# A change to a kernel

A Trainium2 kernel in raw Bass. Each change is traced through the code before it is run; then its result is given, and at the end why.

## The inputs

From the reference program:

~~~python
kernel_name = 'mk_gnn_resnorm_d4_gnn_r32_d0b686'
~~~

The reference program's inputs, by name, type and shape:

~~~text
x: float32 [3125, 256]
src: int32 [50000]
dst: int32 [50000]
edge_attr_3: float32 [50000, 3]
edge_weight: float32 [50000]
L0_gnn_weight: float32 [512, 256]
L0_gnn_bias: float32 [256]
L1_gnn_W: float32 [256, 256]
L1_gnn_a_src: float32 [8, 32]
L1_gnn_a_dst: float32 [8, 32]
L1_gnn_edge_W: float32 [256, 3]
L1_gnn_edge_b: float32 [256]
L1_gnn_bias: float32 [256]
L2_gnn_W_gcn: float32 [256, 64]
L2_gnn_b_gcn: float32 [64]
L2_gnn_g0: float32 [64]
L2_gnn_beta0: float32 [64]
L2_gnn_W1: float32 [64, 256]
L2_gnn_a_src1: float32 [4, 64]
L2_gnn_a_dst1: float32 [4, 64]
L2_gnn_b1: float32 [256]
L2_gnn_g1: float32 [256]
L2_gnn_beta1: float32 [256]
L2_gnn_W2: float32 [256, 256]
L2_gnn_a_src2: float32 [4, 64]
L2_gnn_a_dst2: float32 [4, 64]
L2_gnn_b2: float32 [256]
L2_gnn_g2: float32 [256]
L2_gnn_beta2: float32 [256]
L3_gnn_l0_w1: float32 [256, 256]
L3_gnn_l0_b1: float32 [256]
L3_gnn_l0_g1: float32 [256]
L3_gnn_l0_be1: float32 [256]
L3_gnn_l0_w2: float32 [256, 256]
L3_gnn_l0_b2: float32 [256]
L3_gnn_l0_g2: float32 [256]
L3_gnn_l0_be2: float32 [256]
L3_gnn_l1_w1: float32 [256, 256]
L3_gnn_l1_b1: float32 [256]
L3_gnn_l1_g1: float32 [256]
L3_gnn_l1_be1: float32 [256]
L3_gnn_l1_w2: float32 [256, 256]
L3_gnn_l1_b2: float32 [256]
L3_gnn_l1_g2: float32 [256]
L3_gnn_l1_be2: float32 [256]
L3_gnn_l2_w1: float32 [256, 256]
L3_gnn_l2_b1: float32 [256]
L3_gnn_l2_g1: float32 [256]
L3_gnn_l2_be1: float32 [256]
L3_gnn_l2_w2: float32 [256, 256]
L3_gnn_l2_b2: float32 [256]
~~~

## The kernel

This version passes the check below. Parts that the changes do not touch are left out, as marked.

~~~python
from contextlib import ExitStack
import concourse.bass as bass
from concourse import mybir
P = 128
N = 3125
NT = 25
NP = NT * P
E = 50000
ET = 392
EB, EQ = 4, 98
S = ET + NT - 1
SB, SQ = 4, 104
UN, HU = 16, 8
AU = 32
# ... lines 15 to 18 left out
CARRY = NC * CW - ET + 1
# ... lines 20 to 22 left out
HOLD, GRP = 8, 5
# ... lines 24 to 29 left out
GW = 272
# ... lines 31 to 38 left out
QU = 4
AK = 2 * 32 + 3 * 4
# ... lines 41 to 49 left out
AX = mybir.AxisListType
# ... lines 51 to 55 left out
def build(nc, a):
    with ExitStack() as ctx:
        def sb(name, shape, dt=F32):
            return ctx.enter_context(nc.sbuf_tensor(name, shape, dt))
        def sem(name):
            return ctx.enter_context(nc.semaphore(name))
        def dram(name, shape, dt=F32):
            return nc.dram_tensor(name, shape, dt).ap()
# ... lines 64 to 72 left out
        alpha = score_sb[:, NT * GW:NT * GW + S * 8].rearrange("p (s h) -> p s h", s=S)
# ... lines 74 to 92 left out
        iota_p = sb("iota_p", [P, 1])
        iota_m = sb("iota_m", [P, 1])
        ident = sb("ident", [P, P])
        before = sb("before", [P, P])
        ones = sb("ones", [P, P])
# ... lines 98 to 116 left out
        flat_s = shared_sb[:, 0:UN * GW]
        flat_o = onehot[:, :, :].rearrange("p u w -> p (u w)")
        attr_c = flat_s[0:AK, 0:QU * P].bitcast(BF16).rearrange("p (h k e) -> p h k e", h=2, k=QU)
        lo_hot = flat_s[:, 512:512 + UN * NT].rearrange("p (u t) -> p u t", u=UN)
        MIX1, MIX2 = NT + D // 8 + 1, NT + 3
        mixed1 = shared_sb[:, 6656:6656 + 2 * QU * 8 * MIX1].rearrange("p (r u h w) -> p r u h w", r=2, u=QU, h=8)
# ... lines 123 to 129 stand in the diff
        flat_h = score_sb[:, 0:NT * GW]
        wide = flat_a[:, 16 * GW:16 * GW + UN * P].bitcast(BF16).rearrange("p (q n e) -> p q n e", q=UN // QU, n=2)
        src_b = flat_a[:, 0:152].bitcast(BF16)[:, 0:3 * 4 * NT].rearrange("p (m h t) -> p m h t", m=3, h=4)
# ... lines 133 to 154 left out
        hot_t0 = flat_o[:, 0:1024].rearrange("p (h e) -> p h e", h=2)
# ... lines 156 to 179 left out
        ring = {"gcn": shared_sb[:, 0:HOLD * GRP * CW // 2].bitcast(BF16).rearrange("p (r c w) -> p r c w", r=HOLD, c=GRP),
# ... lines 181 to 196 left out
        ps = ctx.enter_context(nc.psum_tensor("ps", [P, 8, 512], F32))
        table = [dram(f"table{k}", (NP, D)) for k in range(3)]
        t_adj = dram("t_adj", (ACELLS, 1), BF16)
        t_key = dram("t_key", (S, P))
# ... lines 201 to 212 stand in the diff
        step_mm = sem("step_mm")
        step_acc = sem("step_acc")
        w_ready = sem("w_ready")
        dv = sem("dv")
        moved = [sem(f"moved{k}") for k in range(NACC)]
        attr_in = [sem(f"attr_in{h}") for h in range(2)]
        key_in = [sem(f"key_in{h}") for h in range(2)]
        adj_in = [sem(f"adj_in{r}") for r in range(HOLD)]
        adj_used = sem("adj_used")
        def runs(end, *names):
            return [(n + end, c) for n, c in names]
        def by_layer(name, *counts):
            return [(f"{name}{k}", c) for k, c in enumerate(counts)]
        turns = [(n, NT) for n in ("x2", "gcnt", "gatt1", "gatt2", "l2r", "x3", "gint0", "gint1")]
        dense = ("gcn", "gin0", "gin1", "gin2")
        parts = [(f"{c}{n}", 1 if c else (5 if n == "gcn" else NT)) for n in dense for c in ("", "c")]
        products = [(n, NT) for n in ("gcn", "gat1", "gat2", "gin_last")]
        gin = [(n, 2 * len(NODE_CHUNKS)) for n in ("gin_mm1_0", "gin_mm2_0", "gin_mm1_1", "gin_mm2_1", "gin_mm1_2")]
        norms = [(n, 1) for n in ("gcn", "gat1", "gat2", "gin0a", "gin0b", "gin1a", "gin1b", "gin2a")]
        rooted = [("ln0", NG)] + [(n, 1) for n in ("deg", "ln1", "bn_gcn", "bn_gat1", "bn_gat2", "ln2", "bn_gin0a", "bn_gin0b",
                                   "bn_gin1a", "bn_gin1b", "bn_gin2a", "ln3")]
        shared = [runs("_tp", *turns), runs("_ev", *turns), runs("_mm", *products), runs("_ev", *products),
                  gin, runs("_ev", *gin), [("var_" + n, c) for n, c in rooted], [("std_" + n, c) for n, c in rooted],
                  [("bnsc_" + n, c) for n, c in norms],
                  by_layer("al_t", 8, 4, 4), by_layer("scan_f", 8, 4, 4), by_layer("scan_r", 8, 4, 4), by_layer("peak_t", 8, 4, 4),
                  by_layer("peak_ev", 8, 4, 4), by_layer("ends", 2, 2, 2), by_layer("carried", 2, 2, 2), by_layer("carry_t", 2, 2, 2),
                  by_layer("segs_done", 1, 1, 1), by_layer("lrelu", 1, 1, 1), by_layer("alpha_sub", 1, 1, 1), by_layer("exp", 1, 1, 1),
                  by_layer("scores", 1, 1, 1), by_layer("ln", NG, 1, 1, 1), by_layer("gin_z", 1, 1, 1), by_layer("gin_h", 1, 1),
                  [(f"elu_neg{k}", 2) for k in (1, 2)], [(f"elu_exp{k}", 2) for k in (1, 2)],
                  [(f"{n}{k}", 1) for k in (1, 2) for n in ("gat_in", "self_sub", "gat_out")] + [("elu2", 1)],
                  [("self_w1", 1), ("self_w2", 1)],
# ... lines 244 to 249 stand in the diff
            base, signal = 0, sem("s_" + group[0][0])
            for name, n in group:
                stage[name] = (signal, base)
                base += n
        def done(name):
            if name not in stage:
                stage[name] = (sem("s_" + name), 0)
            return stage[name][0]
        def count(name, n):
            return done(name), stage[name][1] + n
        block = ctx.enter_context(nc.Block())
        IDX = {n: i for i, n in enumerate(ROWS)}
        COL = {n: i for i, n in enumerate(COLS)}
# ... lines 263 to 273 left out
        turn_at = {k: n for n, k in enumerate(turn_order)}
        product_at = {k: n for n, k in enumerate(product_order)}
# ... lines 276 to 287 left out
        def _(sp):
# ... lines 289 to 297 left out
            first = NP - CARRY
# ... lines 299 to 317 left out
            put(t_attr.rearrange("(b q) e -> q b e", b=SB), attr_b.rearrange("p b m e -> p b (m e)"), done("attr_out"))
# ... lines 319 to 323 left out
            def on_each(t, first, n):
                return t[bass.ds(first, n), :].rearrange("s e -> (s e)").unsqueeze(0).to_broadcast([P, n * P])
            sp.wait_ge(*count("key_out", 32))
            with sp.Fori(0, L0IT) as i:
                for q in range(L0N):
                    k, h = L0N * i + q, q % 2
                    sp.wait_ge(*count("key_used", k + 1))
                    sp.sem_inc(done("sp_go"), 1)
                    sp.dma_start(wide_key[:, h, :], on_each(t_key, i * L0U + q * L0H, L0H)).then_inc(key_in[h], 16)
                    sp.wait_ge(*count("l0_hot", k + 1))
                    sp.wait_ge(*count("l0_eq", k + 1))
                    sp.sem_inc(done("sp_go"), 1)
                    sp.dma_start(wide0[:, h, :], on_each(t_drel, i * L0U + q * L0H, L0H)).then_inc(wide0_in[h], 16)
                    sp.dma_start(wide_src[:, h, :], on_each(t_src, i * L0U + q * L0H, L0H)).then_inc(src_in[h], 16)
# ... lines 338 to 340 left out
            for g in range(NG):
# ... lines 342 to 346 left out
                for k in range(NACC):
                    into = flat_a[:, g * GRP * D:(g + 1) * GRP * D] if k == 0 else group_in[g][:, k - 1, :]
                    put(into.rearrange("p (t d) -> p t d", t=GRP), t_neigh[k][g * GRP * P:(g + 1) * GRP * P, :].rearrange("(t p) d -> p t d", p=P),
# ... lines 350 to 372 stand in the diff
                    at = lap * NC * GRP + j
                    if at >= HOLD:
                        sp.wait_ge(adj_used, at - HOLD + 1)
# ... lines 376 to 383 left out
            ring_in("gcn", 0, 0, NC * GRP)
            score_rows(1)
            sp.wait_ge(*count("gcn_mm", NT))
            put(weights[:, 2:4, 0:D], a["L2_gnn_W2"].rearrange("(c p) n -> p c n", p=P), done("ld_gat2"))
            score_rows(2)
            for l in range(3):
# ... lines 390 to 396 left out
                put(weights[:, 0:2, 0:D], a[f"L3_gnn_l{l}_w1"].rearrange("(c p) n -> p c n", p=P), done(f"ld_gin{l}"))
                put(weights[:, 2:4, 0:D], a[f"L3_gnn_l{l}_w2"].rearrange("(c p) n -> p c n", p=P), done(f"ld_gin{l}"))
# ... lines 399 to 405 left out
        def _(pool):
# ... lines 407 to 410 left out
            pool.iota(iota_p[:, :], [[0, 1]], 0, 1, allow_small_or_imprecise_dtypes=True).then_inc(done("iota"), 1)
            pool.memset(ones[:, :], 1.0).then_inc(done("iota"), 1)
            pool.wait_ge(*count("te", 1))
            for b in range(SB):
                at = bass.IndirectOffsetOnAxis(ap=te_i[:, b:b + 1], axis=0)
                pool.indirect_dma_start(key_i[:, b, :], None, a["dst2"], at).then_inc(done("key_rows"), 16)
                pool.indirect_dma_start(srow_i[:, b, :], None, a["src2"], at).then_inc(done("src_rows"), 16)
# ... lines 418 to 424 stand in the diff
                for u in range(L0H):
                    if not first:
                        pool.wait_ge(moved[u], 16 * k)
                    pool.sem_inc(done("l0_prev" if u == L0H - 1 else "pool_go"), 1)
                    pool.indirect_dma_start(t_neigh[u], bass.IndirectOffsetOnAxis(ap=idx_b[:, q * L0H + u:q * L0H + u + 1], axis=0),
                                            msg[:, q * L0H + u, :], None, compute_op=ALU.add).then_inc(moved[u], 16)
            pool.sem_inc(done("l0_prev"), 3)
            pool.wait_ge(*count("zero_tab", 16 * NACC * (NT + 1)))
            l0_scatter(0, 0, first=True)
            with pool.Fori(0, L0IT - 1) as i:
                for q in range(1, L0N + 1):
                    l0_scatter(L0N * i + q, q % L0N)
            for q in range(1, L0N):
                l0_scatter(L0N * (L0IT - 1) + q, q)
# ... lines 439 to 452 stand in the diff
                pool.wait_ge(*count("dst_mm", 3))
                pool.sem_inc(done("pool_go"), 1)
                for j in range(EDGES_T):
                    if j >= NACC:
                        pool.wait_ge(moved[j % NACC], 16 * (L0K + j // NACC))
                    pool.indirect_dma_start(t_adj, bass.IndirectOffsetOnAxis(ap=adj_x[:, j:j + 1], axis=0), counts[:, j:j + 1],
                                            None).then_inc(moved[j % NACC], 16)
            def carry_ends(name, ready):
                pool.wait_ge(*ready)
                for i, n in enumerate(SEQ):
                    if i >= 2:
                        pool.wait_ge(*count("agg_mm_" + name, i - 1))
                    pool.sem_inc(done("pool_go"), 1)
                    for k in range(CT):
                        last = pool.tensor_scalar(ends_at[:, i % 2, k, :], iota[:, :], carry_d[:, n, k:k + 1], None, ALU.is_equal)
# ... lines 468 to 473 stand in the diff
                        pool.wait_ge(idx_ready, (S // HU) * g + 4 * i + h + 1)
                        pool.sem_inc(done("pool_go"), 1)
                        for c in (2 * h, 2 * h + 1):
# ... lines 477 to 482 left out
                            pool.sem_inc(done("pool_go"), 1)
                            for u in range(c * GU, c * GU + GU):
                                pool.indirect_dma_start(slots[:, u, 0:w], None, tab, bass.IndirectOffsetOnAxis(ap=idx_a[:, u:u + 1], axis=0)
                                                        ).then_inc(gath[c] if c < NACC else moved[c - NACC], 16)
            adjacency()
# ... lines 488 to 494 stand in the diff
        @block.tensor
        def _(pe):
            pe.sem_inc(step_mm, AU)
            pe.sem_inc(done("l0_pre"), 2)
            pe.sem_inc(done("enc_free"), 2)
            pe.sem_inc(done("src_mm"), 2)
            pe.sem_inc(done("dst_mm"), 2)
            pe.sem_inc(done("l0_x"), 2)
            tn_regs = [pe.alloc_register(f"pe_tn{u}") for u in range(UN)]
            def tiles_of(first, n):
                pe.load(tn_regs[0:n], tn_i[0:1, bass.ds(first, n)])
# ... lines 506 to 516 left out
            for b in range(EB):
                mm = pe.matmul(ps[:, 0, 0:S], ones[0:EQ, :], mask_t[:, b, :], start=(b == 0), stop=(b == EB - 1))
            for o in range(SB):
                for b in range(EB):
                    mm = pe.matmul(ps[0:SQ, 1, o:o + 1], mask_t[:, b, o * SQ:(o + 1) * SQ], ones[0:EQ, 0:1],
# ... lines 522 to 578 left out
            def first_layer_nodes():
# ... lines 580 to 585 left out
                for g in range(NG + 2):
                    if g < NG:
                        now = range(GRP * g, GRP * g + GRP)
# ... lines 589 to 594 left out
                    if g >= 2:
                        now = range(GRP * (g - 2), GRP * (g - 2) + GRP)
# ... lines 597 to 600 left out
                        for t in now:
# ... lines 602 to 609 left out
            def node_rows(name, chunks, p, w, wait, n):
                pe.wait_ge(*count(wait, n))
                for t in range(NT):
                    if t >= 4:
                        pe.wait_ge(*count(name + "_ev", t - 3))
                    for j, c in enumerate(chunks):
# ... lines 616 to 619 left out
            def look_up(k, H):
                pe.wait_ge(*count(f"scores{k}", 1))
                ahead = 2 if k == 0 else 1
                with pe.Fori(0, S // UN) as i:
                    at = tiles_of(i * UN, UN)
                    for q in range(UN // QU):
                        n = 4 * (S // UN) * k + 4 * i + q
                        if k == 0:
                            pe.wait_ge(attr_in[q % 2], 48 * (2 * i + q // 2 + 1))
                            pe.wait_ge(*count("enc_done", 4 * i + q + 2))
                            for j in range(QU):
# ... lines 631 to 637 stand in the diff
                            if k == 0:
# ... lines 639 to 651 stand in the diff
                                mm = pe.matmul(ps[:, 2 + q % 2, 24 * j:24 * j + 24], hot, dst_b[:, bass.ds(at[q * QU + j], 1), :, :],
                                               start=True, stop=True)
                        mm.then_inc(done("dst_mm"), 1)
                pe.wait_ge(*count("dst_used", 4 * (S // UN) * (k + 1) + 2))
            def max_segments(k, H):
                pe.wait_ge(*count(f"lrelu{k}", 1))
                for h in range(H):
                    if h >= 4:
                        pe.wait_ge(*count(f"scan_f{k}", h - 3))
                    for b in range(SB):
                        mm = pe.transpose(ps[0:SQ, h % 4, b * P:(b + 1) * P], alpha[:, b * SQ:(b + 1) * SQ, h], ident[:, :])
# ... lines 663 to 680 left out
            def add_up(g, w):
                with pe.Fori(0, S // AU) as i:
# ... lines 683 to 791 left out
            for l in range(3):
# ... lines 793 to 800 left out
                pe.wait_ge(*count(f"ld_gin{l}", 32))
                def gin_mm(name, w0, src):
                    n = 0
                    for n0, w in NODE_CHUNKS:
                        for m in range(DC):
                            if n >= 4:
                                pe.wait_ge(*count(name + "_ev", n - 3))
                            for c in range(DC):
                                mm = pe.matmul(ps[:, 4 + n % 4, 0:w], weights[:, w0 + c, m * P:(m + 1) * P], src[:, c, n0:n0 + w],
# ... lines 810 to 818 left out
                else:
                    node_rows("gin_last", (2, 3), P, D, f"gin_z{l}", 1)
        @block.scalar
# ... lines 822 to 827 stand in the diff
                act.wait_ge(key_in[h], 8 * (k - h) + 16)
                act.wait_ge(*count("key_eq", k + 1))
                for j in range(L0H):
                    last = act.activation(key_gap[:, j * P:(j + 1) * P], wide_key[:, h, j * P:(j + 1) * P], ACT.Abs,
                                          bias=adj_nf[:, bass.ds(i * L0U + q * L0H + j, 1)])
# ... lines 833 to 835 left out
                act.activation(key_eq[:, h, :], key_gap, ACT.Relu, bias=ones[:, 0:1], scale=-1.0).then_inc(done("key_eq"), 1)
                act.wait_ge(*count("l0_pre", k + 3))
                act.wait_ge(*count("l0_prev", k + 1))
                act.activation(msg[:, q * L0H:q * L0H + L0H, :].rearrange("p u d -> p (u d)"),
                               ps[:, 4 + 2 * h:6 + 2 * h, :].rearrange("p b d -> p (b d)"), ACT.Copy).then_inc(done("l0_evac"), 1)
            act.sem_inc(done("key_eq"), 1)
# ... lines 842 to 844 left out
            with act.Fori(0, NT) as i:
                act.dma_start(by_source[:, :, bass.ds(i, 1), :].rearrange("p n c w -> p n (c w)"), nothing).then_inc(done("adj_zero"), 16)
# ... lines 847 to 850 left out
            def turned(name, n_tiles, p, c, dst, bank=0):
                for t in range(n_tiles):
                    act.wait_ge(*count(name + "_tp", t + 1))
                    act.activation(dst[0:p, 0:c, t * P:(t + 1) * P], ps[0:p, bank + t % 4, 0:c * P].rearrange("p (c n) -> p c n", c=c),
                                   ACT.Copy).then_inc(done(name + "_ev"), 1)
# ... lines 856 to 859 left out
            def rows_out(name, w, scale=None):
                for t in range(NT):
                    act.wait_ge(*count(name + "_mm", t + 1))
                    act.activation(hrows[:, t, 0:w], ps[:, 4 + t % 4, 0:w], ACT.Copy,
                                   scale=1.0 if scale is None else scale(t)).then_inc(done(name + "_ev"), 1)
            def encoded():
                with act.Fori(0, S // UN) as i:
                    for q in range(UN // QU):
                        n = 4 * i + q
# ... lines 869 to 874 stand in the diff
                        act.wait_ge(*count("dst_used", 4 * i + q + 1))
# ... lines 876 to 890 stand in the diff
            def first_indices(g):
                for h in range(AU // HU):
                    index(g, 0, h)
            def indices(g):
                with act.Fori(1, S // AU) as i:
                    for h in range(AU // HU):
                        index(g, i, h)
            def split(name, n, src, p0, rest, p1, ready):
                for t in range(n + 1):
                    if t < n:
                        act.wait_ge(*ready(t))
                        act.activation(p0(t), src(t), ACT.Copy).then_inc(done("p0_" + name), 1)
                    if t > 0:
                        act.wait_ge(*count("rest_" + name, t))
                        act.activation(p1(t - 1), rest(t - 1), ACT.Copy).then_inc(done("p1_" + name), 1)
            def weights_of(k, H):
                for h in range(H):
                    act.wait_ge(*count(f"peak_t{k}", h + 1))
                    act.activation(peak[:, :, h], ps[:, h % 4, 0:S], ACT.Copy).then_inc(done(f"peak_ev{k}"), 1)
                act.wait_ge(*count(f"alpha_sub{k}", 1))
                act.activation(alpha[:, :, 0:H], alpha[:, :, 0:H], ACT.Exp).then_inc(done(f"exp{k}"), 1)
            def turned_tile(kind, t, dst):
                n = turn_at[kind, t]
                act.wait_ge(*count("node_turn", n + 1))
                act.activation(dst, ps[:, n % 4, 0:D].rearrange("p (c n) -> p c n", c=DC), ACT.Copy).then_inc(done("node_turn_ev"), 1)
            def first_layer_nodes():
                for g in range(NG + 2):
# ... lines 918 to 920 left out
                    if 1 <= g <= NG:
                        now = slice(GRP * (g - 1), GRP * g)
                        act.wait_ge(*count("var_ln0", g))
                        act.activation(small[:, now, 1], small[:, now, 0], ACT.Sqrt).then_inc(done("std_ln0"), 1)
                    if g >= 2:
                        now = range(GRP * (g - 2), GRP * (g - 2) + GRP)
# ... lines 927 to 930 left out
                        for t in now:
                            turned_tile("l1", t, cols[:, :, t * P:(t + 1) * P])
                        for t in now:
                            n = product_at["l1", t]
                            act.wait_ge(*count("node_mm", n + 1))
                            act.activation(hrows[:, t, 0:GW], ps[:, 4 + n % 4, 0:GW], ACT.Copy).then_inc(done("l1_ev"), 1)
# ... lines 937 to 949 left out
            rows_out("gcn", 64, lambda t: deg[:, t, 1:2])
            five = lambda g: slice(GRP * g, GRP * g + GRP)
            split("gcn", 5, lambda g: hrows[:, five(g), 0:64], lambda g: h_gcn[:, five(g), 0, :], lambda g: rest_gcn[:, five(g), :],
# ... lines 953 to 958 left out
            act.activation(cols[0:64, 0, :], cols[0:64, 0, :], ACT.Identity, bias=bnsc[0:64, 0, 1:2],
                           scale=bnsc[0:64, 0, 0:1]).then_inc(done("gat_in1"), 1)
# ... lines 961 to 967 stand in the diff
                act.wait_ge(*count(f"self_sub{k}", 1))
                act.activation(small[:, :, 0:4], small[:, :, 0:4], ACT.Exp).then_inc(done(f"self_w{k}"), 1)
# ... lines 970 to 975 left out
            def biased(name, dst, bias):
                n = 0
                for n0, w in NODE_CHUNKS:
                    for m in range(DC):
                        act.wait_ge(*count(name, n + 1))
                        act.activation(dst[:, m, n0:n0 + w], ps[:, 4 + n % 4, 0:w], ACT.Identity,
                                       bias=vec(bias, m)).then_inc(done(name + "_ev"), 1)
                        n += 1
            def relu_scaled(name, buf, ready):
                act.wait_ge(*count("bnsc_" + name, 1))
                for c in range(DC):
                    last = act.activation(buf[:, c, :], buf[:, c, :], ACT.Relu, bias=bnsc[:, c, 1:2], scale=bnsc[:, c, 0:1])
                last.then_inc(done(ready), 1)
            for l in range(3):
# ... lines 990 to 995 left out
                act.activation(c_gin[:, :, :], ps[:, 0:2, :], ACT.Copy).then_inc(done(f"carry_ev_gin{l}"), 1)
# ... lines 997 to 1008 left out
        def _(dve):
# ... lines 1010 to 1014 left out
            dve.sem_inc(step_acc, RING)
            for name, n in (("src_used", 2), ("dst_used", 2), ("l0_eq", 2), ("l0_msg", 2), ("l0_hot", 2), ("key_used", 2), ("counted", 2)):
                dve.sem_inc(done(name), n)
# ... lines 1018 to 1115 left out
            dve.tensor_scalar(trash_p, iota_p[:, :], float(TRASH), None, ALU.add).then_inc(done("pre"), 1)
            dve.wait_ge(*count("pre", 1))
            def l0_hot(k, h):
                dve.wait_ge(wide0_in[h], 8 * (k - h) + 16)
                dve.wait_ge(*count("l0_x", k + 1))
                dve.tensor_scalar(hot_t0[:, h, :], wide0[:, h, :], iota_p[:, :], None, ALU.is_equal).then_inc(done("l0_hot"), 1)
            def l0_quarter(k, q, last=False):
                h = q % 2
                half = slice(h * L0H, h * L0H + L0H)
                now = bass.ds(k * L0H, L0H)
# ... lines 1126 to 1129 left out
                dve.tensor_tensor(eq[:, half, :], wide_src[:, h, :].rearrange("p (u e) -> p u e", u=L0H),
                                  src_xf[:, now].unsqueeze(2).to_broadcast([P, L0H, P]), ALU.is_equal).then_inc(done("l0_eq"), 1)
# ... lines 1132 to 1141 left out
                dve.tensor_reduce(cnt, v, AX.X, ALU.add).then_inc(done("l0_dv"), 1)
                dve.tensor_scalar(l0d, src_xf[:, now], -1.0, trash_p, ALU.mult, ALU.add).then_inc(done("l0_dv"), 1)
# ... lines 1144 to 1147 left out
                dve.tensor_tensor(idx_b[:, q * L0H:q * L0H + L0H], l0m, src_xf[:, now], ALU.add).then_inc(done("l0_sidx"), 1)
                dve.wait_ge(*count("key_eq", k + 2))
                dve.tensor_reduce(counted_f[:, now], key_eq[:, h, :].rearrange("p (u e) -> p u e", u=L0H), AX.X, ALU.add).then_inc(done("counted"), 1)
# ... lines 1151 to 1172 left out
            def fold(k, H, p, chunks, src_row, dst_row, loaded):
# ... lines 1174 to 1178 left out
                for j, r in enumerate((src_row, dst_row)):
                    link(dve.tensor_tensor(folded[0:p, 0:n, :], w[:, :, 0:D], row(r)[0:p, :].unsqueeze(1).to_broadcast([p, n, D]), ALU.mult))
                    last = dve.tensor_reduce(w[:, :, D + 8 * j:D + 8 * j + H], folded[0:p, 0:n, :].rearrange("p c (h d) -> p c h d", h=H),
                                             AX.X, ALU.add)
# ... lines 1183 to 1185 left out
            def node_scores(k, H, name):
# ... lines 1187 to 1189 left out
                else:
# ... lines 1191 to 1193 left out
                    dve.tensor_copy(src_b[:, 0, :, :], src)
                    link(dve.tensor_copy(dst_b[:, :, 0, :], node_s[:, :, 8:16]))
                    dve.tensor_tensor(src_r, src, src_b[:, 0, :, :], ALU.subtract)
                    link(dve.tensor_tensor(dst_r, node_s[:, :, 8:16], dst_b[:, :, 0, :], ALU.subtract))
                    dve.tensor_copy(src_b[:, 1, :, :], src_r)
                    link(dve.tensor_copy(dst_b[:, :, 1, :], dst_r))
                    dve.tensor_tensor(src_b[:, 2, :, :], src_r, src_b[:, 1, :, :], ALU.subtract)
                    dve.tensor_tensor(dst_b[:, :, 2, :], dst_r, dst_b[:, :, 1, :], ALU.subtract).then_inc(done(f"scores{k}"), 1)
            def edge_scores(k, H):
# ... lines 1203 to 1208 stand in the diff
                    dve.wait_ge(*count("sc_dv", first + per * i + 1))
                    for q in range(quarters):
                        n = 4 * (S // UN) * k + 4 * i + q
                        now = bass.ds(i * UN + q * QU, QU)
                        hot = lo_hot[:, q * QU:(q + 1) * QU, :].unsqueeze(2).to_broadcast([P, QU, H, NT])
                        mix1, mix2 = mixed1[:, q % 2], mixed2[:, q % 2]
                        if q >= 2:
                            dve.wait_ge(*count("sc_dv", first + per * i + q))
                        dve.wait_ge(*count("src_mm", n + 3))
                        if k == 0:
                            for b in range(2):
                                last = dve.tensor_tensor(mix1[:, 2 * b:2 * b + 2, :, 0:NT],
                                                         ps[:, b, 0:2 * NT * H].rearrange("p (u h t) -> p u h t", u=2, h=H),
                                                         hot[:, 2 * b:2 * b + 2], ALU.mult)
                            last.then_inc(done("src_used"), 1)
                            dve.wait_ge(*count("enc_done", 4 * i + q + 3))
                            dve.wait_ge(*count("dst_mm", n + 3))
                            dve.tensor_copy(mix1[:, :, :, NT + 32:NT + 33], ps[:, 4:8, D + 8:D + 16].unsqueeze(3))
                            last = dve.tensor_tensor(mix1[:, :, :, NT:NT + 32], enc[:, q * QU:q * QU + QU, :].rearrange("p u (h d) -> p u h d", h=8),
                                                     ps[:, 4:8, 0:D].rearrange("p u (h d) -> p u h d", h=8), ALU.mult)
                            last.then_inc(done("dst_used"), 1)
                            dve.wait_ge(*count("src_used", n + 3))
                            dve.wait_ge(*count("dst_used", n + 3))
                            dve.tensor_reduce(alpha[:, now, :], mix1, AX.X, ALU.add).then_inc(done("sc_dv"), 1)
                        else:
                            dve.tensor_tensor(mix2[:, :, :, 0:NT], ps[:, q % 2, 0:QU * NT * H].rearrange("p (u h t) -> p u h t", u=QU, h=H),
# ... lines 1235 to 1245 stand in the diff
                dve.scalar_tensor_tensor(al, al, 0.2, al, ALU.mult, ALU.max).then_inc(done(f"lrelu{k}"), 1)
                dve.wait_ge(*count(f"lrelu{k}", 1))
                for h in range(H):
# ... lines 1249 to 1287 left out
            def add_up(g, w, H):
                columns = ps[:, 7, 0:P]
                link(dve.tensor_copy(columns, iota[:, 0:P]))
                def prepare(i, h):
                    half, pair = slice(h * HU, h * HU + HU), slice(h % 2 * HU, h % 2 * HU + HU)
                    now = bass.ds(i * AU + h * HU, HU)
# ... lines 1294 to 1299 left out
                    dve.tensor_tensor(onehot[:, pair, :], columns.unsqueeze(1).to_broadcast([P, HU, P]),
                                      drel[:, now].unsqueeze(2).to_broadcast([P, HU, P]), ALU.is_equal).then_inc(oh_ready, 1)
# ... lines 1302 to 1353 left out
            def first_layer_nodes():
# ... lines 1355 to 1366 left out
                def spread(g):
                    now = range(GRP * g, GRP * g + GRP)
# ... lines 1369 to 1371 left out
                    for t in now:
                        last = dve.bn_stats(stats[:, t, 0:6], resid[:, t, :])
                    link(last)
                    for t in now:
                        last = dve.bn_aggr(mv[:, t, :], stats[:, t, 0:6])
                    link(last)
                    now = slice(GRP * g, GRP * g + GRP)
                    dve.tensor_scalar(small[:, now, 0], mv[:, now, 1], LN_EPS, None, ALU.add).then_inc(done("var_ln0"), 1)
                def centred(g):
                    now = slice(GRP * g, GRP * g + GRP)
                    dve.wait_ge(*count("std_ln0", g + 1))
                    link(dve.reciprocal(small[:, now, 2], small[:, now, 1]))
                    dve.scalar_tensor_tensor(small[:, now, 3], mv[:, now, 0], -1.0, small[:, now, 2], ALU.mult, ALU.mult).then_inc(done("ln0"), 1)
# ... lines 1385 to 1387 left out
                dve.memset(attr_c[:, :, :, :], 0.0).then_inc(done("attr_clear"), 1)
# ... lines 1389 to 1400 left out
                        centred(g - 2)
            first_layer_nodes()
# ... lines 1403 to 1408 stand in the diff
            link(dve.reciprocal(small[:, :, :], small[:, :, :]))
            acc4 = accum[:, :, 0:D].rearrange("p t (h d) -> p t h d", h=8)
# ... lines 1411 to 1414 left out
            dve.sem_inc(done("var_deg"), 1)
# ... lines 1416 to 1419 left out
            split("gcn", 5, lambda g: hrows[:, five(g), 0:64], lambda g: h_gcn[:, five(g), 0, :], lambda g: rest_gcn[:, five(g), :],
                  lambda g: h_gcn[:, five(g), 1, :], lambda g: h_gcn[:, five(g), 2, :])
            dve.wait_ge(adj_used, GRP)
            dve.tensor_reduce(c_gcn, ps[:, 0:4, 0:192].rearrange("p v (m d) -> p v d m", m=3), AX.X, ALU.add).then_inc(done("carry_ev_gcn"), 1)
# ... lines 1424 to 1426 left out
            for i, n in enumerate(SEQ):
                dve.wait_ge(*count("agg_mm_gcn", i + 1))
                w = 1 if i == 0 else 4
                last = dve.tensor_reduce(accum[:, 4 * n:4 * n + w, 0:64],
                                         ps[:, 4 * (i % 2):4 * (i % 2) + w, 0:192].rearrange("p v (m d) -> p v d m", m=3), AX.X, ALU.add)
# ... lines 1432 to 1443 left out
            for k in (1, 2):
# ... lines 1445 to 1456 left out
                dve.sem_inc(done(f"self_sub{k}"), 1)
# ... lines 1458 to 1477 left out
                dve.sem_inc(done("gat_in2" if k == 1 else "elu2"), 1)
# ... lines 1479 to 1551 left out
~~~

## The check

Each version is built for the chip and then run in the instruction-level simulator with its race detector on. The run must end, and the outputs must be finite and agree with the reference within bounds. A version can fail by a data race, a semaphore race, a deadlock, NaN or inf, wrong values, a read of memory that it has not written, or a refusal by the build. The simulator fills memory that was never written with NaN and refuses most reads of bytes that still belong to an earlier tile.

## Change 1, to the kernel above

~~~diff
--- before.py
+++ after.py
@@ -123,7 +123,8 @@
         mixed2 = shared_sb[:, 6656:6656 + 2 * QU * 4 * MIX2].rearrange("p (r u h w) -> p r u h w", r=2, u=QU, h=4)
         apart = flat_s[:, 3072:3072 + 2 * QU * P].rearrange("p (h e) -> p h e", h=2)
         hot_t = flat_o.rearrange("p (h n e) -> p h n e", h=2, n=2)
-        hot_b = flat_o[:, 0:2 * QU * P].bitcast(BF16).rearrange("p (h n e) -> p h n e", h=2, n=2)
+        hot_b = flat_o[:, :].bitcast(BF16).rearrange("p (q n e) -> p q n e", q=UN // QU, n=2)
+        hot_k = flat_s[:, 1024:1024 + 2 * QU * P].bitcast(BF16).rearrange("p (h n e) -> p h n e", h=2, n=2)
         enc = accum[:, 0:16, 0:D]
         segs = accum[0:SQ, :, :].rearrange("p t w -> p (t w)")[:, 0:8 * SB * P].rearrange("p (h b e) -> p h b e", h=8, b=SB)
         flat_a = accum[:, :, :].rearrange("p t w -> p (t w)")
@@ -201,12 +202,14 @@
         t_hi = dram("t_hi", (S, P), BF16)
         t_drel = dram("t_drel", (S, P), BF16)
         t_src = dram("t_src", (S, P))
+        t_hot = dram("t_hot", (S // QU, P, 2 * QU * P), BF16)
         t_neigh = [dram(f"t_neigh{k}", (NP + P, D)) for k in range(NACC)]
         t_attr = dram("t_attr", (S, 12 * P), BF16)
         gath = [sem(f"gath{c}") for c in range(NACC)]
         wide_in = [sem(f"wide_in{q}") for q in range(UN // QU)]
         src_in = [sem(f"src_in{h}") for h in range(2)]
         wide0_in = [sem(f"wide0_in{h}") for h in range(2)]
+        hot_kept = [sem(f"hot_kept{h}") for h in range(2)]
         idx_ready = sem("idx_ready")
         msg_ready = sem("msg_ready")
         oh_ready = sem("oh_ready")
@@ -244,6 +247,7 @@
                   [("p0_" + n, c) for n, c in parts], [("rest_" + n, c) for n, c in parts],
                   [("p1_" + n, c) for n, c in parts], [("split_" + n, c) for n, c in parts],
                   [("carry_ev_" + n, 1) for n in dense], [("carry_tp_" + n, 1) for n in dense[1:]],
+                  [("ld_" + n, 16) for n in ("w0", "w1", "gcn", "gat1")], [("ld_gat2", 16)] + by_layer("ld_gin", 32, 32, 32),
                   [("ends_" + n, NC) for n in dense], [("agg_mm_" + n, NC) for n in dense], [("agg_ev_" + n, NC) for n in dense]]
         stage = {}
         for group in shared:
@@ -350,23 +354,41 @@
                         done(f"ld_neigh{g % 2}"))
             def score_rows(k):
                 sp.wait_ge(*(count("node_mm", product_at["l0", NT - 1] + 1), count("gcnt_ev", NT), count("gat_in2", 1))[k])
-                with sp.Fori(0, S // UN) as i:
+                if k == 1:
+                    for h in range(2):
+                        sp.wait_ge(hot_kept[h], 16 * (S // QU // 2) + 16)
+                if k > 0:
+                    with sp.Fori(0, S // UN) as i:
+                        for q in range(UN // QU):
+                            sp.wait_ge(*count("dst_mm", 4 * (S // UN) * k + 4 * i + q - 1))
+                            sp.sem_inc(done("sp_go"), 1)
+                            sp.dma_start(hot_b[:, q, :, :].rearrange("p n e -> p (n e)"),
+                                         t_hot[bass.ds(4 * i + q, 1), :, :].rearrange("a p e -> p (a e)")).then_inc(wide_in[q], 16)
+                    return
+                def keep(i, q):
+                    sp.wait_ge(*count("hot_k", 4 * i + q + 2))
+                    sp.sem_inc(done("sp_go"), 1)
+                    sp.dma_start(t_hot[bass.ds(4 * i + q, 1), :, :].rearrange("a p e -> p (a e)"),
+                                 hot_k[:, q % 2, :, :].rearrange("p n e -> p (n e)")).then_inc(hot_kept[q % 2], 16)
+                def fetch(i, q):
+                    sp.wait_ge(*count("hot_s", 4 * i + q + 1))
+                    sp.sem_inc(done("sp_go"), 1)
+                    for j, t in enumerate((t_hi, t_drel)):
+                        sp.dma_start(wide[:, q, j, :], on_each(t, i * UN + q * QU, QU)).then_inc(wide_in[q], 16)
+                    sp.wait_ge(*count("attr_clear", 1))
+                    sp.wait_ge(*count("enc_free", 4 * i + q + 1))
+                    for b in range(3):
+                        sp.dma_start(attr_c[32 * b:32 * b + 12, q % 2, :, :],
+                                     t_attr.rearrange("s (r e) -> r s e", r=12)[:, bass.ds(i * UN + q * QU, QU), :]
+                                     ).then_inc(attr_in[q % 2], 16)
+                for q in range(UN // QU):
+                    fetch(0, q)
+                with sp.Fori(1, S // UN) as i:
                     for q in range(UN // QU):
-                        n = 4 * (S // UN) * k + 4 * i + q
-                        sp.wait_ge(*count("hot_s", n + 1))
-                        sp.sem_inc(done("sp_go"), 1)
-                        if k > 0:
-                            sp.wait_ge(*count("hot_t", n - S // QU + 1))
-                            sp.sem_inc(done("sp_go"), 1)
-                        for j, t in enumerate((t_hi, t_drel)):
-                            sp.dma_start(wide[:, q, j, :], on_each(t, i * UN + q * QU, QU)).then_inc(wide_in[q], 16)
-                        if k == 0:
-                            sp.wait_ge(*count("attr_clear", 1))
-                            sp.wait_ge(*count("enc_free", 4 * i + q + 1))
-                            for b in range(3):
-                                sp.dma_start(attr_c[32 * b:32 * b + 12, q % 2, :, :],
-                                             t_attr.rearrange("s (r e) -> r s e", r=12)[:, bass.ds(i * UN + q * QU, QU), :]
-                                             ).then_inc(attr_in[q % 2], 16)
+                        keep(i - 1, q)
+                        fetch(i, q)
+                for q in range(UN // QU):
+                    keep(S // UN - 1, q)
             adj_view = t_adj.rearrange("(n p g w) o -> n g p (w o)", n=NC, p=P, g=NT // GRP)
             def ring_in(into, lap, first, last):
                 for j in range(first, last):
@@ -418,7 +440,6 @@
                 pool.indirect_dma_start(ew_g[:, b, :], None, a["ew2"], at).then_inc(done("ew_rows"), 16)
                 pool.indirect_dma_start(attr_g[:, b, :], None, a["attr"], at).then_inc(done("attr_rows"), 16)
             pool.sem_inc(done("hot_s"), UN // QU)
-            pool.sem_inc(done("hot_t"), UN // QU)
             def l0_scatter(k, q, first=False):
                 pool.wait_ge(*count("l0_evac", k + 3))
                 pool.wait_ge(*count("l0_sidx", k + 1))
@@ -439,14 +460,6 @@
             for u in range(L0H):
                 pool.wait_ge(moved[u], 16 * L0K)
             pool.sem_inc(done("l0_scat_all"), 1)
-            def one_hots(k):
-                with pool.Fori(0, S // UN) as i:
-                    for q in range(UN // QU):
-                        n = 4 * (S // UN) * k + 4 * i + q
-                        pool.wait_ge(wide_in[q], 32 * ((S // UN) * k + i + 1))
-                        pool.wait_ge(*count("dst_mm", n + 1))
-                        pool.sem_inc(done("pool_go"), 1)
-                        pool.tensor_scalar(hot_b[:, q % 2, 1, :], wide[:, q, 1, :], iota_p[:, :], None, ALU.is_equal).then_inc(done("hot_t"), 1)
             def adjacency():
                 pool.wait_ge(*count("adj_zero", 16 * NT))
                 pool.wait_ge(*count("counts", 1))
@@ -468,6 +481,9 @@
                     last.then_inc(done("ends_" + name), 1)
             def gathers(g, tab, w, ready, n):
                 pool.wait_ge(*count(ready, n))
+                if g == 0:
+                    for h in range(2):
+                        pool.wait_ge(hot_kept[h], 16 * (S // QU // 2) + 16)
                 pool.wait_ge(*count("sc_dv", (UN // QU + 1) * (S // UN) * (g + 1)))
                 with pool.Fori(0, S // AU) as i:
                     for h in range(AU // HU):
@@ -488,7 +504,6 @@
             gathers(0, table[0], D, "table0", 16)
             carry_ends("gcn", (step_mm, AU + S))
             for k in (1, 2):
-                one_hots(k)
                 gathers(k, table[k], D, f"table{k}", 16)
             for l in range(3):
                 carry_ends(f"gin{l}", (step_mm, AU + 3 * S) if l == 0 else count(f"agg_mm_gin{l - 1}", NC))
@@ -631,7 +646,10 @@
                                 mm = pe.matmul(ps[:, 2 + j // 2, (j % 2) * D:(j % 2) * D + D], attr_c[:, q % 2, j, :], attr_wb[:, :],
                                                start=True, stop=True)
                             mm.then_inc(done("enc_free"), 1)
-                        pe.wait_ge(*count("hot_s", n + 1 + UN // QU))
+                        if k == 0:
+                            pe.wait_ge(*count("hot_s", n + 1 + UN // QU))
+                        else:
+                            pe.wait_ge(wide_in[q], 32 * (S // UN) + 16 * ((S // UN) * (k - 1) + i + 1))
                         pe.wait_ge(*count("src_used", n + ahead))
                         for j in range(QU):
                             out = ps[:, j // 2, (j % 2) * NT * H:(j % 2 + 1) * NT * H] if k == 0 else ps[:, q % 2, j * NT * H:(j + 1) * NT * H]
@@ -639,13 +657,13 @@
                                 mm = pe.matmul(out, hot_t[:, q % 2, 0, j * P:(j + 1) * P], src_ht[:, :, :], start=True, stop=True)
                                 continue
                             for m in range(3):
-                                mm = pe.matmul(out, hot_b[:, q % 2, 0, j * P:(j + 1) * P], src_b[:, m, :, :], start=(m == 0), stop=(m == 2))
+                                mm = pe.matmul(out, hot_b[:, q, 0, j * P:(j + 1) * P], src_b[:, m, :, :], start=(m == 0), stop=(m == 2))
                         mm.then_inc(done("src_mm"), 1)
+                        pe.wait_ge(*count("dst_used", n + ahead))
                         if k > 0:
-                            pe.wait_ge(*count("hot_t", n - S // QU + 1 + UN // QU))
-                        pe.wait_ge(*count("dst_used", n + ahead))
+                            pe.wait_ge(*count("dst_copied", n - S // QU + 1))
                         for j in range(QU):
-                            hot = (hot_t if k == 0 else hot_b)[:, q % 2, 1, j * P:(j + 1) * P]
+                            hot = hot_t[:, q % 2, 1, j * P:(j + 1) * P] if k == 0 else hot_b[:, q, 1, j * P:(j + 1) * P]
                             if k == 0:
                                 mm = pe.matmul(ps[:, 4 + j, 0:GW], hot, hrows[:, bass.ds(at[q * QU + j], 1), :], start=True, stop=True)
                             else:
@@ -822,6 +840,10 @@
         def _(act):
             act.sem_inc(done("l0_evac"), 2)
             act.sem_inc(done("enc_done"), 2)
+            act.sem_inc(done("hot_k"), 1)
+            act.sem_inc(done("dst_copied"), 2)
+            for h in range(2):
+                act.sem_inc(hot_kept[h], 16)
             act.wait_ge(*count("pre", 1))
             def l0_evac(i, q):
                 k, h = L0N * i + q, q % 2
@@ -869,6 +891,7 @@
                         act.wait_ge(wide_in[q], 32 * (i + 1))
                         act.wait_ge(*count("dst_mm", n + 1))
                         act.wait_ge(*count("hot_s", n + UN // QU))
+                        act.wait_ge(*count("hot_k", n + 1))
                         act.activation(apart[:, :, :], wide[:, q, :, :], ACT.Abs, bias=iota_m[:, :]).then_inc(done("apart"), 1)
                         act.wait_ge(*count("apart", n + 1))
                         act.activation(hot_t[:, q % 2, :, :], apart[:, :, :], ACT.Relu, bias=ones[:, 0:1], scale=-1.0).then_inc(done("hot_s"), 1)
@@ -876,15 +899,18 @@
                         act.wait_ge(*count("enc_free", 4 * i + q + 3))
                         act.activation(enc[:, q * QU:q * QU + QU, :], ps[:, 2:4, :].rearrange("p b (j d) -> p (b j) d", j=2),
                                        ACT.Relu).then_inc(done("enc_done"), 1)
-            def src_one_hots(k):
+                        act.wait_ge(hot_kept[q % 2], 8 * (4 * i + q - q % 2) + 16)
+                        act.activation(hot_k[:, q % 2, :, :], apart[:, :, :], ACT.Relu, bias=ones[:, 0:1], scale=-1.0).then_inc(done("hot_k"), 1)
+            def dst_copies(k):
+                first = (UN // QU + 1) * (S // UN) * k
                 with act.Fori(0, S // UN) as i:
                     for q in range(UN // QU):
                         n = 4 * (S // UN) * k + 4 * i + q
-                        act.wait_ge(wide_in[q], 32 * ((S // UN) * k + i + 1))
-                        act.wait_ge(*count("src_mm", n + 1))
-                        act.activation(apart[:, q % 2, :], wide[:, q, 0, :], ACT.Abs, bias=iota_m[:, :]).then_inc(done("apart"), 1)
-                        act.wait_ge(*count("apart", 4 * (S // UN) * k + 4 * i + q + 1))
-                        act.activation(hot_b[:, q % 2, 0, :], apart[:, q % 2, :], ACT.Relu, bias=ones[:, 0:1], scale=-1.0).then_inc(done("hot_s"), 1)
+                        act.wait_ge(*count("dst_mm", n + 3))
+                        act.wait_ge(*count("sc_dv", first + (UN // QU + 1) * i + (q if q >= 2 else q - 1)))
+                        act.activation(mixed2[:, q % 2, :, :, NT:NT + 3],
+                                       ps[:, 2 + q % 2, 0:24 * QU].rearrange("p (u m h) -> p u h m", u=QU, m=3)[:, :, 0:4, :],
+                                       ACT.Copy).then_inc(done("dst_copied"), 1)
             def index(g, i, h):
                 act.wait_ge(step_mm, S * g + AU * i + HU * h + HU)
                 act.activation(idx_a[:, h * HU:h * HU + HU], src_x[:, bass.ds(i * AU + h * HU, HU)], ACT.Copy).then_inc(idx_ready, 1)
@@ -961,7 +987,7 @@
             for k in (1, 2):
                 rows_out(f"gat{k}", GW)
                 put_table(k)
-                src_one_hots(k)
+                dst_copies(k)
                 first_indices(k)
                 weights_of(k, 4)
                 indices(k)
@@ -1203,6 +1229,11 @@
                 quarters = UN // QU
                 per = quarters + 1
                 first = per * (S // UN) * k
+                def summed(i, q):
+                    n = 4 * (S // UN) * k + 4 * i + q
+                    dve.wait_ge(*count("src_used", n + 3))
+                    dve.wait_ge(*count("dst_copied", n - S // QU + 3))
+                    dve.tensor_reduce(alpha[:, bass.ds(i * UN + q * QU, QU), 0:4], mixed2[:, q % 2], AX.X, ALU.add).then_inc(done("sc_dv"), 1)
                 with dve.Fori(0, S // UN) as i:
                     dve.tensor_tensor(lo_hot, iota[:, 0:NT].unsqueeze(1).to_broadcast([P, UN, NT]),
                                       src_lo[:, bass.ds(i * UN, UN)].unsqueeze(2).to_broadcast([P, UN, NT]), ALU.is_equal).then_inc(done("sc_dv"), 1)
@@ -1235,11 +1266,11 @@
                                               hot, ALU.mult).then_inc(done("src_used"), 1)
                             dve.wait_ge(*count("dst_mm", n + 3))
                             d4 = ps[:, 2 + q % 2, 0:24 * QU].rearrange("p (u m h) -> p u h m", u=QU, m=3)
-                            dve.tensor_copy(mix2[:, :, :, NT:NT + 3], d4[:, :, 0:4, :])
                             dve.tensor_reduce(peak[:, now, 4:8], d4[:, :, 4:8, :], AX.X, ALU.add).then_inc(done("dst_used"), 1)
-                            dve.wait_ge(*count("src_used", n + 3))
-                            dve.wait_ge(*count("dst_used", n + 3))
-                            dve.tensor_reduce(alpha[:, now, 0:4], mix2, AX.X, ALU.add).then_inc(done("sc_dv"), 1)
+                            if q >= 1:
+                                summed(i, q - 1)
+                    if k > 0:
+                        summed(i, quarters - 1)
                 dve.wait_ge(*count("sc_dv", first + per * (S // UN)))
             def softmax(k, H):
                 al = alpha[:, :, 0:H]
@@ -1403,6 +1434,8 @@
             node_scores(0, 8, "l1_ev")
             edge_scores(0, 8)
             softmax(0, 8)
+            for h in range(2):
+                dve.wait_ge(hot_kept[h], 16 * (S // QU // 2) + 16)
             link(dve.memset(slots[:, :, D + 8:D + 9], 1.0))
             add_up(0, D + 9, 8)
             link(dve.tensor_scalar(small[:, :, :], accum[:, :, D:D + 8], 1e-10, None, ALU.max))
~~~

### Trace

1. The diff, hunk by hunk.
- Views: `hot_b` grows to four quarters over all of `flat_o`; new `hot_k` at `flat_s` 1024..2047.
- New DRAM `t_hot` (104, 128, 1024) bf16; new semaphores `hot_kept[0..1]`.
- `shared`: the `ld_` names merge into two semaphores.
- SP `score_rows`: for k = 0 `keep` stores `hot_k` to `t_hot`; for k > 0 `t_hot` is loaded into `hot_b[:, q]` on `wide_in[q]`.
- Pool: the `hot_t` preload and `one_hots` are removed; `gathers(0)` waits on `hot_kept`.
- PE `look_up`: for k > 0 it waits on `wide_in[q]` and `dst_copied`, and reads `hot_b[:, q]`.
- ACT: preloads `hot_k` 1, `dst_copied` 2, `hot_kept` 16; writes `hot_k`; `dst_copies` replaces `src_one_hots`, reads PSUM bank `2 + q % 2` and writes `mixed2`.
- DVE: the copy from `d4` is removed, `summed` trails one quarter, and a `hot_kept` wait precedes the `slots` memset.

2. Numbers. S = 392 + 25 − 1 = 416, S // UN = 26, S // QU = 104, quarters = 4, per = 5. Quarter number n = 104k + 4i + q.

3. Space of `hot_k`. In fp32 columns `attr_c` is 0..511, `lo_hot` 512..911, `hot_k` 1024..2047, `apart` 3072..4095, `mixed1`/`mixed2` from 6656. No overlap among these. `hot_k` holds 2048 bf16 = 2 × 2 × 512, which matches its rearrange. `hot_b` needs 4 × 2 × 512 bf16 = 2048 fp32 columns; `hot_t` as (2, 2, 512) fp32 is also 2048, so the shape fits `flat_o`.

4. Merged `ld_` semaphores. Bases are 0, 16, 32, 48 for w0, w1, gcn, gat1, and 0, 16, 48, 80 for gat2, gin0..2. A wait at 16 is ambiguous if two loads of one group are in flight together. The lines that issue the first group, and the waits ahead of the gin loads, are left out; this place cannot be decided from the printed code.

5. `apart` and `hot_k` on ACT, k = 0. Trip n writes `apart` after `wait_ge("hot_k", n + 1)`. The preload gives 1, and the `hot_k` write of trip n−1 raises the count to n + 1, so the new reader of `apart` has finished before the overwrite. The reader itself follows `wait_ge("apart", n + 1)`.

6. `hot_k` against `keep`. `keep` for n waits `hot_k` ≥ n + 2, reached by the write of trip n. ACT at trip n waits `hot_kept[h]` ≥ 8(n − h) + 16: n = 0 and 1 need 16 (preload), n = 2 needs 32 (keep 0 landed), n = 103 needs 8·102 + 16 = 832 = 16 + 51 keeps, through keep 101. Only one store per semaphore is in flight, since keep n + 2 needs the write that waited for keep n. The final value is 16 + 52·16 = 848 = 16·52 + 16, the figure that SP, Pool and DVE wait for.

7. Can SP and ACT lock each other? SP order: fetch 0..3, keep 0, fetch 4, keep 1, fetch 5, and so on. Fetch 2 waits `enc_free` ≥ 3 (PE trip 0 needs `attr_in` of fetch 0 only), fetch 3 waits 4 (PE trip 1, which follows trip 0's need of `hot_s` from ACT trip 0). ACT trip 2 ends waiting for keep 0, which needs fetch 3 issued and ACT trip 0 done; both hold without ACT trip 2's last write. Fetch 4 waits `enc_free` ≥ 5, from PE trip 2's first matmuls, which need `enc_done` ≥ 4 (ACT trip 1). The tail keeps 100..103 run after fetch 103. The chain advances.

8. Loads into `hot_b`, k > 0. `dst_mm` is n + 3 after trip n. SP waits n − 1, so trip n−4, the last reader of `hot_b[:, q]`, is complete; the tensor engine page of the Trainium skill states that matmuls end in program order, which covers the source matmuls too. `wide_in[q]` stands at 32·26 = 832 after k = 0; PE waits 832 + 16(26(k−1) + i + 1): 848 for k = 1, i = 0, 1248 for i = 25, 1264 for k = 2, i = 0, one load each. `t_hot` is complete by the 848 wait at k == 1. `flat_o` is also `onehot` of `add_up`; the first loads sit behind `gcnt_ev` and `gat_in2`, stages that come later than the preceding `add_up` in the printed order.

9. PE overwrite of bank `2 + q % 2`, k > 0. `dst_copied` is m + 3 after copy m = n − 104. PE waits m + 1, so copy m−2 of the same bank is done; `dst_used` ≥ n + 1 covers the DVE read of n−2. The writer is held off both readers.

10. `sc_dv` and `mixed2`. Per trip i the increments are `lo_hot` (first + 5i + 1), then `summed` of q = 0..3 (+2..+5), the same totals as before. The ACT copy at q = 2 waits +2 (summed of q = 0, same half), q = 3 waits +3, q = 0 waits 5i − 1 (previous q = 2), q = 1 waits 5i (previous q = 3). `summed(i, q)` waits `dst_copied` ≥ m + 3 and `src_used` ≥ n + 3, both writers. DVE issues summed(q−2) during quarter q−1 or, for q = 1, at the end of the trip before, so the copy at q is never starved. The DVE write of `mix2` at q = 0, 1 follows the wait for +1; since `lo_hot` is queued behind the earlier sums on the strict-FIFO vector queue, that path is ordered.

11. The two readers of bank `2 + q % 2`. Before the change both reads of `d4` were on DVE. Now ACT has `act.wait_ge(*count("dst_mm", n + 3))` followed by the Copy from `ps[:, 2 + q % 2, 0:24 * QU]`, and DVE has `dve.wait_ge(*count("dst_mm", n + 3))` followed by `tensor_reduce(peak[:, now, 4:8], d4[:, :, 4:8, :], ...)`. Does anything order them? Take k = 1, i = 0, q = 0, n = 104: ACT waits `dst_mm` ≥ 107 and `sc_dv` ≥ 129, long met. DVE waits `sc_dv` ≥ 131, `src_mm` ≥ 107, `dst_mm` ≥ 107. ACT never waits on `dst_used`; DVE waits on `dst_copied` only in `summed`, after the reduce. At q = 2 ACT's `sc_dv` wait is met by summed(0), which DVE issues before the reduce of q = 2, so it puts no order there either. Both engines are released by one increment onto bank 2, all four quadrants, ACT on h 0..3 and DVE on h 4..7.

12. Is a read beside a read at disjoint columns allowed? The PSUM page of the Trainium skill states that two different engines on one bank and quadrant collide, ScalarE read with VectorE read included, whether the bytes are the same or not, and that guarding goes by bank. The pair of step 11 is such an unordered conflict, repeated in every quarter of k = 1 and 2.

13. Remaining places. ACT reads PSUM fp32 and writes SBUF, which is legal; both new DMAs are bf16 to bf16 on SP, with no cast. Removed with `one_hots` and `src_one_hots` are the waits on `wide_in`, `dst_mm`, `src_mm` and `apart`; steps 8 and 9 show their replacements.

14. Weighing. The missing order of steps 11 and 12 exists on every schedule, from n = 104 on bank 2. The merged `ld_` counts of the first group would be met earlier in the run but rest on unprinted lines and are only possible. The forecast is a PSUM bank conflict between the ACT copy and the DVE reduce, reported as a data race.

Verdict before the run: it fails with a data race (chance of passing: 17 in 100).

### Result

The version failed with a data race.

~~~text
PsumBankConflict: PSUM bank conflict (core 0): DVE READ(ps) and the earlier Activation READ(ps) both use PSUM bank 2, partitions 0-31, and nothing orders them: the earlier instruction is Activation instruction #1350 and engine DVE is only synchronized with Activation instructions through #1348.
Prior Instruction I-12344 : ACT Activation wait:S[s_sc_dv]>=R[Activation_tmp_12341] out=[dt.float32@shared_sb_set+6681:[[10752, 128], [28, 16], [1, 3]]] in=[dt.float32@ps_set+1024:[[4096, 128], [24, 4], [1, 4], [8, 3]], 0, 1, 0] func=ActivationFunctionType.Copy  update:S[s_dst_copied]++1
Current Instruction I-15497 : DVE TensorReduce out=[dt.float32@score_sb_set:R[DVE_tmp_15504][[13456, 128], [8, 4], [1, 4]]] in=[dt.float32@ps_set+1028:[[4096, 128], [24, 4], [1, 4], [8, 3]]] op=AluOpType.add axis=AxisListType.X  update:S[s_dst_used]++1
~~~

## Trying a fix

Steps 11 and 12 found this fault: Activation #1350 is the copy into `mixed2` (`ps_set+1024`), and the DVE reduce reads `ps_set+1028` in bank 2 while synchronized only through #1348. The reduce needs a wait on its own quarter's `dst_copied`, placed ahead of it.

~~~diff
--- before.py
+++ after.py
@@ -1266,4 +1266,5 @@
                                               hot, ALU.mult).then_inc(done("src_used"), 1)
                             dve.wait_ge(*count("dst_mm", n + 3))
+                            dve.wait_ge(*count("dst_copied", n - S // QU + 3))
                             d4 = ps[:, 2 + q % 2, 0:24 * QU].rearrange("p (u m h) -> p u h m", u=QU, m=3)
                             dve.tensor_reduce(peak[:, now, 4:8], d4[:, :, 4:8, :], AX.X, ALU.add).then_inc(done("dst_used"), 1)
~~~

Copy m brings `dst_copied` to m + 3, so each reduce follows its copy; the next copy on that bank follows PE's `dst_used` wait. The new risk is a deadlock, but copy q needs only `summed` of q − 2, issued in quarter q − 1, or in the trip before. The merged `ld_` counts for `gat2` and the gin layers rest on left-out lines and remain the main doubt; passing is likelier than not. Chance of passing: 83 in 100.

The patched version passed the check.

The run confirms that the wait on `dst_copied` removes the conflict, with no deadlock and no fault from the merged `ld_` counts; it was not run on a chip. It is a cure. It gives up overlap of copy and reduce within a quarter. "needs" is too strong: making ACT wait on `dst_used` would also order them. "needs only `summed`" is false: copy q also waits for `dst_mm` ≥ n + 3. `summed`'s `dst_copied` wait is now redundant.

## Why change 1 failed

The rule is in the PSUM page of the Trainium skill: two engines that access one bank and quadrant at the same time collide, ScalarE read with VectorE read included, even at disjoint columns. In the kernel before the change both reads of `d4` were on DVE, one engine. By that page a chip would raise `PSUM_COLLISION` and readers mostly get wrong data whenever the two overlap (not run).

The trace in hindsight. Steps 11 and 12 decided it. Their missing order holds on recount, but step 11's "ACT never waits on `dst_used`" is too wide: `encoded` waits on it for k = 0 with `act.wait_ge(*count("dst_used", 4 * i + q + 1))`. `dst_copies` has no such wait, so the pair stays unordered for k = 1 and 2. Step 4 rested on left-out lines; the patched version keeps the merged `ld_` groups, and the simulator found no semaphore race there. Step 8's order of the first `hot_b` loads behind `add_up` rested on left-out lines too; the patched version keeps those loads as they were and passed.

To carry over. When one of two reads of the same PSUM bank and quadrant moves to another engine, check that semaphore waits, direct or through other engines, order the two readers themselves; if both only wait on the same matmul count, they are free to collide there, even at disjoint columns.
